# A change to a kernel

A Trainium2 kernel in raw Bass. Each change is traced through the code before it is run; then its result is given, and at the end why.

## The inputs

From the reference program:

~~~python
kernel_name = 'mk_flamingo_gated_d1_seqx_r4_9af99c'
~~~

The reference program's inputs, by name, type and shape:

~~~text
x: float32 [8, 256, 256]
ctx_1024: float32 [8, 120, 256]
g_xattn: float32 [1]
g_ffn: float32 [1]
L0_xattn_W: float32 [256, 256]
L0_xattn_b: float32 [256]
L0_ffn_expert_sel: float32 [64, 256]
L0_ffn_keys: float32 [64, 256, 128]
L0_ffn_values: float32 [64, 128, 256]
~~~

## The kernel

This version passes the check below. Parts that the changes do not touch are left out, as marked.

~~~python
from contextlib import ExitStack
import concourse.bass as bass
from concourse import mybir
from concourse.bass import ds
F32 = mybir.dt.float32
BF16 = mybir.dt.bfloat16
I32 = mybir.dt.int32
U32 = mybir.dt.uint32
ALU = mybir.AluOpType
ACT = mybir.ActivationFunctionType
AX = mybir.AxisListType
P = 128
EPS = 1e-5
TABLES = "natural_log_exp_and_others"
class At:
    def __init__(self, offset, register=None, step=0):
        self.offset, self.register, self.step = offset, register, step
    def __add__(self, n):
        return At(self.offset + n, self.register, self.step)
    def __sub__(self, n):
        return self + -n
    @property
    def value(self):
        return self.offset if self.register is None else self.register * self.step + self.offset
    def div(self, n):
        return At(self.offset // n, self.register, self.step // n)
    def mod(self, n):
        return self.offset % n
def after(engine, semaphore, count, each=1):
    if not isinstance(count, At):
        count = At(count)
    if count.register is None and count.offset <= 0:
        return
    engine.wait_ge(semaphore, count.value * each)
def flamingo_block(nc, x, ctx, g_xattn, g_ffn, w_q, b_q, expert_sel, keys, values, out):
    B, S, D = x.shape
    M = ctx.shape[1]
    E = expert_sel.shape[0]
    F = keys.shape[2]
    K = 4
    N = B * S
    C = D // P
    T = N // P
    TB = S // P
    MS = M + E
    OS = D + E
    W = D + 1
    Q = 4
    H = P // Q
    PITCH = P + N
    NOWHERE = float(1 << 20)
    FR = 2
    FE = 16
    RB = 5
    R = 10
    ALONE = 40
    MIXED = "eeqeeqeeeqeeqeeqe" * 2
    GROUPS = 2
    TILES = ALONE + len(MIXED)
    QUADS = MIXED.count("q")
    GE, GQ = (MIXED.count(kind) // GROUPS for kind in "eq")
    V = 2
    REST = 25
    RING = 3
    PAIRS = R // 2
    UNITS = N * K // H - Q * Q
    SPARE = Q * (QUADS + REST * V)
    PAIR = 2 * M
    PT = 2 * TB
    ADDED = (1, 3, 6, 8, 10, 13)
    LATE = 24
# ... lines 72 to 77 left out
    x_slots = nc.dram_tensor("x_slots", [E * PITCH, W], F32).ap()
    slot_blocks = x_slots.rearrange("(e b r) w -> e b (r w)", e=E, r=FR)
    y_rows = nc.dram_tensor("y_rows", [N * K, D], F32).ap()
    y_tiles = y_rows.rearrange("(t p k) d -> p t (k d)", p=P, k=K)
    with ExitStack() as stack:
        def sb(name, shape, dt=F32):
            return stack.enter_context(nc.sbuf_tensor(name, shape, dt))
        def sem(name):
            return stack.enter_context(nc.semaphore(name))
        bank = stack.enter_context(nc.psum_tensor("bank", [P, 8, 512], F32))
        keys_sb = sb("keys_sb", [P, E * C, F])
# ... lines 89 to 101 left out
        hidT = shared[:, 0:2 * RING * P].rearrange("p (u n) -> p u n", u=2 * RING)
# ... lines 103 to 110 left out
        result_at = by_place[:, 0:TILES + REST * V].bitcast(U32)
# ... lines 112 to 122 left out
        before = sb("before", [P, P], BF16)
# ... lines 124 to 164 left out
        alone_rows = sb("alone_rows", [1, ALONE], I32)
# ... lines 166 to 170 left out
        xg = rows[:, 0:R, :]
        y_sb = rows[:, R:2 * R, 0:D]
        xgT = xT
# ... lines 174 to 180 left out
        pSel, pBq = bank[:, 1, 256:256 + C * E], bank[:, 1, 0:C]
        def pT(i): return bank[:, i, :]
        def pH(i): return bank[:, (3, 6, 7)[i], 0:2 * P]
        def pY(i): return bank[:, 4 + i, :]
        def pSum(i): return bank[:, 6 + i, 0:D]
        end_ps, total_ps = bank[0:E, 5, 2 * UNITS:2 * UNITS + 1], bank[0:1, 5, 2 * UNITS + 4:2 * UNITS + 5]
# ... lines 187 to 202 left out
        p_R, p_picked, p_pos, p_row, p_rows = (sem(f"p_{n}") for n in ("R", "picked", "pos", "row", "rows"))
        scattered = [sem(f"scattered{i}") for i in range(RB)]
        padding_ok, padded, late_in = sem("padding_ok"), sem("padded"), sem("late_in")
        r_count, r_own, r_first, r_units, r_end, r_unit, r_block, r_table, gates_ok = (
            sem(n) for n in ("r_count", "r_own", "r_first", "r_units", "r_end", "r_unit", "r_block", "r_table",
                             "gates_ok"))
        xg_in = [sem(f"xg_in{i}") for i in range(PAIRS)]
        e_T, e_Tc, e_H, e_h, e_Y, e_y, e_at, e_keys, e_values = (
            sem(f"e_{n}") for n in ("T", "Tc", "H", "h", "Y", "y", "at", "keys", "values"))
        y_out = [sem(f"y_out{i}") for i in range(PAIRS)]
# ... lines 213 to 215 left out
        CONSTS = 11
        TABLE = 4
        block = stack.enter_context(nc.Block())
        def live(t):
            return 0 <= t < T
# ... lines 221 to 226 left out
        def unit_of_batch(b):
            return next(n for n, (first, last) in enumerate(units) if first <= b < last)
        def group_of_tile(t):
            return next(n for n, (first, last) in enumerate(groups) if first <= t < last)
        CONTEXT_T = {1: 1, 4: 2, 8: 3}
        CONTEXT_M = {0: 1, 2: 2, 5: 3, 9: 4}
        CONTEXT_BS = {1: 1, 3: 2, 6: 3, 10: 4}
        STAT_T = {1: 1, 3: 2, 6: 3, 10: 4}
        def ahead(t):
            return 0 <= t < 2
        def placed_in(s):
            return [t for t in (s - 3, s - 2) if live(t) and ahead(t) == (t == s - 2)]
        def kind_of(t):
            return "e" if t < ALONE else MIXED[t - ALONE] if t < TILES else "q"
        def expert_at(t):
            return sum(kind_of(s) == "e" for s in range(t))
        def quad_at(t):
            return sum(kind_of(s) == "q" for s in range(t))
        quad_tiles = [t for t in range(TILES) if kind_of(t) == "q"]
        def slots_in(p):
            def landed(pair):
                return sum(16 if kind_of(t) == "e" else 16 * Q for t in (2 * pair, 2 * pair + 1))
            return At(sum(landed(n) for n in range(p.mod(PAIRS), p.offset + 1, PAIRS)), p.register, 2 * 16 * Q)
        def rows_by(p):
            return min(2 * p + 1, p + 2, TILES // 2 - 1) + 1
        def hidden_by(p):
            return min(p + 1, TILES // 2 - 1) + 1
        def begun(by, p):
            return range(by(p - 1) if p else 0, by(p))
        def rest_used(eng):
            eng.wait_ge(r_table, TABLE)
            return nc.values_load_multi_w_load_instructions(
                used_i[0:1, 1:2], engines=[eng.engine], min_val=0, max_val=REST * V,
                skip_runtime_bounds_check_because="it follows from a sum over experts of ceil((count - P) / H)")[1][0]
        def block_experts(eng, quad, quads):
            experts = nc.values_load_multi_w_load_instructions(
                expert_of[0:1, ds((quad.value) * Q, Q * quads)], engines=[eng.engine], min_val=0, max_val=E - 1,
                skip_runtime_bounds_check_because="they are sums over one expert's number at most")[1]
            return [experts[Q * n:Q * n + Q] for n in range(quads)]
        def rest_turns(eng, turn, used):
            with eng.If(used > 0):
                with eng.Fori(0, REST // PAIRS) as i:
                    for n in range(PAIRS):
                        with eng.If(used > i * R + n * V):
                            turn(At(TILES // 2 + n, i, PAIRS), At(QUADS + n * V, i, R))
        @block.sync
        def _(sp):
            def context_in(n):
                b = slice(2 * n, 2 * n + 2)
                sp.dma_start(ctx_sb[:, b, 0:D], ctx[b].rearrange("b m d -> m b d")).then_inc(ctx_in[n], 16)
            def tokens_in(b):
                sp.dma_start(xs[:, TB * b:TB * (b + 1), :].rearrange("p s d -> p (s d)"),
                             x_batches[:, b, :]).then_inc(x_in[b], 16)
            context_in(0)
            tokens_in(0)
            sp.dma_start(wq_sb, w_q.rearrange("(c p) q -> p c q", p=P)).then_inc(wq_in, 16)
            tokens_in(1)
            for n in range(1, B // 2):
# ... lines 285 to 289 left out
            def weights(n):
                sp.dma_start(keys_sb[:, n * C:(n + 8) * C, :], k_src[:, n * C:(n + 8) * C, :]).then_inc(weights_in, 16)
                sp.dma_start(values_sb[:, n:n + 8, :], v_src[:, n:n + 8, :]).then_inc(weights_in, 16)
            for n in range(0, E - LATE, 8):
                weights(n)
            sp.wait_ge(padding_ok, 2)
            for e in range(0, E, FE):
                sp.dma_start(slot_blocks[e:e + FE, 0:P // FR, :].rearrange("e b w -> b e w"),
                             padding[P // 4:P - P // 4].rearrange("b (e w) -> b e w", e=1).broadcast_to([P // FR, FE, FR * W])
                             ).then_inc(padded, 16)
            def rows_at(table, count):
                return nc.values_load_multi_w_load_instructions(
                    table, engines=[sp.engine], min_val=0, max_val=E * PITCH - P,
                    skip_runtime_bounds_check_because="they are slots of the expert or the padding in front")[1]
            def buffer_free(p):
                after(sp, e_h, p - PAIRS + 1)
            def load_last(t, first):
                sp.dma_start(xg[:, t % R, :], x_slots[ds(first, P), :]).then_inc(xg_in[t % R // 2], 16)
            def load_blocks(t, firsts):
                for a, first in enumerate(firsts):
                    sp.dma_start(xg[a * H:(a + 1) * H, t % R, :], x_slots[ds(first, H), :]).then_inc(xg_in[t % R // 2], 16)
            def late_weights(n):
                if n % 3 == 0:
                    first = E - LATE + n // 3 * 4
                    sp.dma_start(keys_sb[:, first * C:(first + 4) * C, :], k_src[:, first * C:(first + 4) * C, :]
                                 ).then_inc(late_in, 16)
                else:
                    first = E - LATE + n // 3 * 4 + n % 3 * 2 - 2
                    sp.dma_start(values_sb[:, first:first + 2, :], v_src[:, first:first + 2, :]).then_inc(late_in, 16)
            def turn_alone(first):
                at_rows = rows_at(alone_rows[0:1, first:first + R], R)
                for u in range(R):
                    if u % 2 == 0:
                        buffer_free(At((first + u) // 2))
                    load_last(first + u, at_rows[u])
                    n = first + u - R
                    if n >= 0 and n % 3 < 2 and n // 3 * 2 + n % 3 < LATE // 4 * 3:
                        late_weights(n // 3 * 2 + n % 3)
            def group_mixed(n):
# ... lines 329 to 331 left out
                for t in range(ALONE + n * each, ALONE + (n + 1) * each):
# ... lines 333 to 337 left out
                    else:
                        load_blocks(t, at_rows[q:q + Q])
                        q += Q
            sp.wait_ge(r_first, 1)
            sp.wait_ge(padded, 16 * E // FE)
            sp.wait_ge(a_S, T)
            sp.wait_ge(a_O, T)
            for n in range(RB):
                sp.wait_ge(scattered[n], 16 * K * len(range(n, T, RB)))
            for first in range(0, ALONE, R):
                turn_alone(first)
            sp.wait_ge(r_first, 2)
            sp.wait_ge(r_table, 1)
            for n in range(GROUPS):
                group_mixed(n)
            used = rest_used(sp)
            def turn(p, quad):
                at_rows = rows_at(rest_rows[0:1, ds(((quad - QUADS).value) * Q, Q * V)], Q * V)
                buffer_free(p)
                for u in range(V):
                    load_blocks(p.offset * 2 + u, at_rows[Q * u:Q * u + Q])
            rest_turns(sp, turn, used)
            def written(p):
                sp.wait_ge(y_out[p % PAIRS], 2 * 16 * len(range(p % PAIRS, p + 1, PAIRS)))
            for p in range(TILES // 2 - PAIRS, TILES // 2):
                written(p)
            with sp.If(used > 0):
                for n in range(REST):
                    with sp.If(used > n * V):
                        written(TILES // 2 + n)
            sp.wait_ge(gates_ok, 1)
            for t in range(T):
                after(sp, yg_in[t % 4], t // 4, 16)
                sp.dma_start(yg[:, t, :], y_tiles[:, t, :]).then_inc(yg_in[t % 4], 16)
            sp.wait_ge(out_done, 16 * (B + 1))
        @block.gpsimd
        def _(pool):
            pool.memset(ident[:], 0.0).then_inc(ident_zero, 1)
            pool.wait_ge(ident_zero, 1)
            pool.affine_select(out=ident[:], in_=ident[:], compare_op=ALU.not_equal, fill=1.0, base=0,
                               pattern=[[-1, P]], channel_multiplier=1).then_inc(ident_ok, 1)
            pool.memset(eps_col[:], EPS).then_inc(consts_ok, 1)
            pool.memset(ones_bf[:], 1.0).then_inc(ones_ok, 1)
            def iota(out, pattern, base=0, channel_multiplier=0):
                return pool.iota(out, pattern=pattern, base=base, channel_multiplier=channel_multiplier,
                                 allow_small_or_imprecise_dtypes=True)
            iota(iota_f[:], [[1, UNITS]]).then_inc(consts_ok, 1)
            iota(region_bf[:, 0, :], [[N, E]]).then_inc(consts_ok, 1)
            iota(region_bf[:, 1, :], [[P, E]], base=P).then_inc(consts_ok, 1)
            pool.wait_ge(ones_ok, 1)
            pool.affine_select(out=before[:], in_=ones_bf[:], compare_op=ALU.is_gt, fill=0.0, base=0,
                               pattern=[[1, P]], channel_multiplier=-1).then_inc(consts_ok, 1)
# ... lines 390 to 400 left out
            for t in range(T):
                pool.wait_ge(p_rows, 2 * (t + 1))
                pool.wait_ge(p_pos, t + 1)
                for k in range(K):
                    pool.indirect_dma_start(
                        x_slots, bass.IndirectOffsetOnAxis(ap=pos_i[:, t * K + k:t * K + k + 1].bitcast(U32), axis=0),
                        rows[:, t % RB * K + k, :], None,
                        bounds_check=last_slot, oob_is_err=False).then_inc(scattered[t % RB], 16)
            def scatter_results(p):
                pool.wait_ge(e_y, p + 1)
                for t in (2 * p, 2 * p + 1):
                    pool.indirect_dma_start(
                        y_rows, bass.IndirectOffsetOnAxis(ap=result_at[:, t:t + 1], axis=0), y_sb[:, t % R, :], None,
                        bounds_check=last_result, oob_is_err=False).then_inc(y_out[p % PAIRS], 16)
            for p in range(TILES // 2):
                scatter_results(p)
# ... lines 417 to 421 left out
        def _(pe):
            def context_T(n):
                pe.wait_ge(ctx_in[n], 16)
                after(pe, c_Mc, n + 1 if n else 0)
                after(pe, c_B, n + 1 if n else 0)
                for c in range(C):
                    for b in range(2):
                        mm = pe.transpose(ctx_ps[:, c * PAIR + b * M:c * PAIR + (b + 1) * M],
                                          ctx_sb[:, 2 * n + b, c * P:(c + 1) * P], ident[0:M, 0:M])
                mm.then_inc(c_T, 1)
            def context_M(n):
                first, last = units[n]
                pe.wait_ge(c_Tc, first // 2 + 1)
                after(pe, c_Mc, n)
                at, width = first % 2 * M, (last - first) * M
                for cq in range(C):
                    for c in range(C):
                        mm = pe.matmul(ctx_ps[:, cq * PAIR + at:cq * PAIR + at + width],
                                       wq_sb[:, c, cq * P:(cq + 1) * P],
                                       ctxT[:, c, at:at + width], start=c == 0, stop=c == C - 1)
                mm.then_inc(c_M, 1)
            def context_B(n):
                first, last = units[n]
                pe.wait_ge(c_Tc, first // 2 + 1)
                after(pe, c_Bc, n)
                after(pe, c_Sc, n)
                at, width = first % 2 * M, (last - first) * M
                for c in range(C):
                    mm = pe.matmul(pBias[:, 0:width], col_sb[:, c, :], ctxT[:, c, at:at + width],
                                   start=c == 0, stop=c == C - 1)
                mm.then_inc(c_B, 1)
            def context_S(n):
                first, last = units[n]
                pe.wait_ge(c_Tc, first // 2 + 1)
                for b in range(first, last):
                    at = b % 2 * M
                    for c in range(C):
                        mm = pe.matmul(pCS[:, (b - first) * E:(b - first + 1) * E], ctxT[:, c, at:at + M],
                                       m_sb[:, c, 0, M:MS], start=c == 0, stop=c == C - 1)
                mm.then_inc(c_S, 1)
            def x_T(t):
                pe.wait_ge(x_in[t // TB], 16)
                after(pe, a_Tc, t)
                for c in range(C):
                    mm = pe.transpose(pX[:, c * P:(c + 1) * P], xs[:, t, c * P:(c + 1) * P], ident[:])
                mm.then_inc(a_T, 1)
            def stat_T(n):
                pe.wait_ge(a_std, n + 1)
                after(pe, a_stc, n)
                first, last = groups[n]
                for t in range(first, last):
                    mm = pe.transpose(pStat[:, (t - first) * P:(t - first + 1) * P], mv1[:, t, :], ident[:])
                mm.then_inc(a_st, 1)
            def choices(t, mask):
                for k in range(K):
                    mm = pe.matmul(rank_ps, mask[:], chosen[:, t % 4, k, :], start=False, stop=False,
                                   skip_group_check=True)
                return mm
# ... lines 480 to 499 left out
            def ranks(t):
                pe.wait_ge(b_hot, t + 1)
                after(pe, p_picked, t)
                if t == 0:
                    for n in range(2):
                        pe.matmul(rank_ps, ones_bf[0:1, :], region_bf[:, n, :], start=n == 0, stop=False,
                                  skip_group_check=True)
                else:
                    choices(t - 1, from_)
                choices(t, before).then_inc(p_R, 1)
# ... lines 510 to 524 left out
            def attended(t):
                b = t // TB
                pe.wait_ge(a_PTc, t + 1)
                pe.wait_ge(c_Sc, unit_of_batch(b) + 1)
                after(pe, a_x2, t)
                after(pe, b_u, t)
                pe.matmul(pO, probsT[:, t % 2, :], ctx_sb[:, b, :], start=True, stop=True).then_inc(a_O, 1)
# ... lines 532 to 570 left out
            pe.matmul(lead_ps, lead[:], unit_of[:], start=True, stop=True).then_inc(r_block, 1)
            pe.matmul(expert_ps, expert_col[:], unit_of[:], start=True, stop=True).then_inc(r_block, 1)
            pe.wait_ge(weights_in, 16 * 2 * (E - LATE) // 8)
            def slots_T(p, ring):
                after(pe, xg_in[p.mod(PAIRS)], slots_in(p))
                for u in range(2):
                    for c in range(C):
                        mm = pe.transpose(pT(ring)[:, u * D + c * P:u * D + (c + 1) * P],
                                          xg[:, 2 * p.mod(PAIRS) + u, c * P:(c + 1) * P], ident[:])
                mm.then_inc(e_T, 1)
            def hidden(u, ring, expert):
                for c in range(C):
                    mm = pe.matmul(pH(ring)[:, u * P:(u + 1) * P], keys_sb[:, expert * C + c, :],
                                   xgT[:, 2 * ring + u, c * P:(c + 1) * P], start=c == 0, stop=c == C - 1)
                return mm
            def hidden_quad(u, ring, quad):
                after(pe, e_keys, quad + 1, Q)
                for a in range(Q):
                    for c in range(C):
                        at = c * P + a * H
                        mm = pe.matmul(pH(ring)[:, u * P + a * H:u * P + (a + 1) * H],
                                       keys_now[quad.mod(2)][:, a, c * F:(c + 1) * F],
                                       xgT[:, 2 * ring + u, at:at + H], start=c == 0, stop=c == C - 1)
                return mm
            def result(u, ring, bank_of, expert):
                return pe.matmul(pY(bank_of)[:, u * D:(u + 1) * D], hidT[:, 2 * ring + u, :], values_sb[:, expert, :],
                                 start=True, stop=True)
            def result_quad(u, ring, bank_of, quad):
                after(pe, e_values, quad + 1, Q)
                for a in range(Q):
                    mm = pe.matmul(pY(bank_of)[a * H:(a + 1) * H, u * D:(u + 1) * D],
                                   hidT[:, 2 * ring + u, a * H:(a + 1) * H], values_now[:, quad.mod(2), a, :],
                                   start=True, stop=True, tile_position=(0, a * H))
                return mm
            pe.wait_ge(c_Mc, len(units))
            for n in range(8):
                pe.matmul(bank[:, 7, 0:D], ident[:], values_sb[:, 0, :], start=True, stop=True)
            pe.wait_ge(r_table, TABLE)
            for p in range(TILES // 2):
                for n in begun(rows_by, p):
                    slots_T(At(n), n % RING)
                for n in begun(hidden_by, p):
                    if n == ALONE // 2:
                        pe.wait_ge(late_in, 16 * 3 * LATE // 4)
                    pe.wait_ge(e_Tc, n + 1)
                    for u in range(2):
                        t = 2 * n + u
                        mm = (hidden(u, n % RING, expert_at(t)) if kind_of(t) == "e" else
                              hidden_quad(u, n % RING, At(quad_at(t))))
                    mm.then_inc(e_H, 1)
                pe.wait_ge(e_h, p + 1)
                after(pe, e_y, p - 1)
                for u in range(2):
                    t = 2 * p + u
                    mm = (result(u, p % RING, p % 2, expert_at(t)) if kind_of(t) == "e" else
                          result_quad(u, p % RING, p % 2, At(quad_at(t))))
                mm.then_inc(e_Y, 1)
            used = rest_used(pe)
            def turn(p, quad):
                slots_T(p, 0)
                after(pe, e_Tc, p + 1)
                for u in range(V):
                    mm = hidden_quad(u, 0, quad + u)
                mm.then_inc(e_H, 1)
                after(pe, e_h, p + 1)
                for u in range(V):
                    mm = result_quad(u, 0, 0, quad + u)
                mm.then_inc(e_Y, 1)
            rest_turns(pe, turn, used)
            pe.transpose(bank[0:M, 0, 0:P], ident[:, 0:M], ident[:]).then_inc(experts_done, 1)
            for n, t in enumerate(ADDED + (T - 1,)):
# ... lines 642 to 651 left out
        def _(act):
# ... lines 653 to 657 left out
            def context_T(n):
                act.wait_ge(c_T, n + 1)
                after(act, c_B, n + 1 if n else 0)
                after(act, c_S, n + 1 if n else 0)
                act.copy(ctxT.rearrange("p c m -> p (c m)"), ctx_ps).then_inc(c_Tc, 1)
            def context_M(n):
                first, last = units[n]
                act.wait_ge(c_M, n + 1)
                act.copy(m_sb[:, :, first:last, 0:M],
                         ctx_ps.rearrange("p (c b m) -> p c b m", c=C, b=2)[:, :, first % 2:first % 2 + last - first, :]
                         ).then_inc(c_Mc, 1)
            def context_B(n):
                first, last = units[n]
                act.wait_ge(c_B, n + 1)
                after(act, c_S, n + 1 if n else 0)
                act.copy(bias_sb[:, first * M:last * M], pBias[:, 0:(last - first) * M]).then_inc(c_Bc, 1)
            def context_S(n):
                first, last = units[n]
                act.wait_ge(c_S, n + 1)
                act.copy(ctx_sb[:, first:last, D:OS],
                         pCS.rearrange("p (b e) -> p b e", b=2)[:, 0:last - first, :]).then_inc(c_Sc, 1)
            def deviation(n):
                first, last = groups[n]
                act.wait_ge(a_var, last)
                act.activation(ln1[:, first:last], mv1[:, first:last, 1], ACT.Ln, bias=eps_col[:]).then_inc(a_ln, 1)
                act.wait_ge(a_ln, n + 1)
                act.activation(mv1[:, first:last, 1], ln1[:, first:last], ACT.Exp, scale=0.5).then_inc(a_std, 1)
            def stat_T(n):
                first, last = groups[n]
                act.wait_ge(a_st, n + 1)
                after(act, a_S, last - 2 * PT)
                at = first % (2 * PT)
                act.copy(statT[:, at:at + last - first, :].rearrange("p t n -> p (t n)"),
                         pStat[:, 0:(last - first) * P]).then_inc(a_stc, 1)
            def x_T(t):
                act.wait_ge(a_T, t + 1)
                after(act, a_S, t - 1)
                act.copy(xT[:, t % 2, :], pX).then_inc(a_Tc, 1)
# ... lines 696 to 710 left out
            def chances(t):
                act.wait_ge(b_u, t + 1)
                act.wait_ge(b_rstd, t + 1)
                after(act, b_score, t - 1)
                act.activation(odds[:, t % 2, :], logit[:, t % 2, :], ACT.Exp, scale=rstd2[:, t:t + 1]).then_inc(b_odds, 1)
                act.wait_ge(b_odds, t + 1)
                after(act, b_at, t - 1)
                act.activation(score[:, t % 2, :], odds[:, t % 2, :], ACT.Copy, bias=-1.0, scale=-1.0).then_inc(b_score, 1)
            def row_copies(t):
                n = t % RB * K
                act.wait_ge(p_row, t + 1)
                act.copy(rows[:, n:n + K, D:W],
                         result_row[:, t * K:(t + 1) * K].rearrange("p (k a) -> p k a", a=1)).then_inc(p_rows, 1)
                act.copy(rows[:, n + 1:n + K, 0:D],
                         rows[:, n:n + 1, 0:D].broadcast_to([P, K - 1, D])).then_inc(p_rows, 1)
            def deviation_behind(t):
                act.wait_ge(b_var, t + 1)
                act.activation(ln2[:, t:t + 1], mv2[:, t, 1:2], ACT.Ln, bias=eps_col[:]).then_inc(b_ln, 1)
                act.wait_ge(b_ln, t + 1)
                act.activation(rstd2[:, t:t + 1], ln2[:, t:t + 1], ACT.Exp, scale=-0.5).then_inc(b_rstd, 1)
            for s in range(T + 3):
# ... lines 732 to 756 left out
                if live(t):
# ... lines 758 to 761 left out
                    after(act, b_u, t - 1)
                    act.copy(own_dot[:, t % 2, :], pS[:, M:MS]).then_inc(b_own, 1)
                if live(s + 1):
                    x_T(s + 1)
# ... lines 766 to 773 left out
                t = s - 1
                if live(t) and not ahead(t):
                    deviation_behind(t)
            def rows_out(p, ring):
                after(act, e_T, p + 1)
                act.copy(xgT[:, 2 * ring:2 * ring + 2, :].rearrange("p u d -> p (u d)"), pT(ring)).then_inc(e_Tc, 1)
            def results_out(p, bank_of):
                after(act, e_Y, p + 1)
                after(act, y_out[p.mod(PAIRS)], p.div(PAIRS), 2 * 16)
                n = 2 * p.mod(PAIRS)
                act.copy(y_sb[:, n:n + 2, :], pY(bank_of).rearrange("p (u d) -> p u d", u=2)).then_inc(e_y, 1)
            for p in range(TILES // 2):
                for n in begun(rows_by, p):
                    rows_out(At(n), n % RING)
                results_out(At(p), p % 2)
            used = rest_used(act)
            def turn(p, quad):
                rows_out(p, 0)
                results_out(p, 0)
            rest_turns(act, turn, used)
            for b in range(B):
                for t in range(TB * b, TB * (b + 1)):
                    if t in ADDED:
                        act.wait_ge(y_sum, ADDED.index(t) + 1)
                        act.copy(xs[:, t, :], pSum(ADDED.index(t) % 2)).then_inc(y_added, 1)
                    if t == T - 1:
                        act.wait_ge(y_sum, len(ADDED) + 1)
                        act.copy(xs[:, t, D // 2:D], pSum(len(ADDED) % 2)[:, D // 2:D]).then_inc(y_added, 1)
                for part in ([slice(0, TB)] if b < B - 1 else [slice(0, 1), slice(1, TB)]):
                    tiles = range(TB * b + part.start, TB * b + part.stop)
                    for t in tiles:
# ... lines 805 to 808 left out
                        if t == T - 1:
                            act.wait_ge(y_added, len(ADDED) + 1)
                    act.dma_start(out_tiles[:, b, part, :], xs[:, tiles.start:tiles.stop, :]).then_inc(out_done, 16)
        @block.vector
        def _(dve):
            def stats_of_x(t):
                if t % TB == 0:
                    dve.wait_ge(x_in[t // TB], 16)
                dve.bn_stats(stats1[:, t, :], xs[:, t, :]).then_inc(a_stats, 1)
                dve.wait_ge(a_stats, t + 1)
                dve.bn_aggr(mv1[:, t, :], stats1[:, t, :]).then_inc(a_var, 1)
            def rstd_of_x(n):
                first, last = groups[n]
                dve.wait_ge(a_std, n + 1)
                dve.reciprocal(rstd1[:, first:last], mv1[:, first:last, 1]).then_inc(a_rstd, 1)
# ... lines 824 to 846 left out
            def picks(t):
                dve.wait_ge(p_R, t + 1)
                dve.tensor_tensor(picked[:, t % 2, :, :], chosen[:, t % 4, :, :],
                                  rank_ps.rearrange("p (a e) -> p a e", a=1).broadcast_to([P, K, E]),
                                  ALU.mult).then_inc(p_picked, 1)
            def places(t):
                dve.wait_ge(p_picked, t + 1)
                with nc.allow_low_precision(reason="one row number and zeros, added in float32 and exact"):
                    dve.tensor_reduce(pos_i[:, t * K:(t + 1) * K], picked[:, t % 2, :, :], AX.X, ALU.add).then_inc(p_pos, 1)
            def highest(t):
                group = group_of_tile(t)
                if t == groups[group][0]:
                    if t > 0:
                        rstd_of_x(group)
                    dve.wait_ge(a_rstd, group + 1)
                dve.wait_ge(a_S, t + 1)
                dve.tensor_reduce(top_dot[:, t:t + 1], pS[:, 0:M], AX.X, ALU.max, negate=True).then_inc(a_dot, 1)
                dve.wait_ge(a_dot, t + 1)
                dve.tensor_scalar(neg_max[:, t:t + 1], top_dot[:, t:t + 1], rstd1[:, t:t + 1], None,
                                  ALU.mult).then_inc(a_max, 1)
# ... lines 867 to 879 left out
            def best(t):
                dve.wait_ge(b_score, t + 1)
                dve.max(top[:, t, :], score[:, t % 2, :]).then_inc(b_top, 1)
            def best_at(t):
                dve.wait_ge(b_top, t + 1)
                dve.max_index(top_at[:, t % 2, :], top[:, t, :], score[:, t % 2, :]).then_inc(b_at, 1)
            def choose(t):
                dve.wait_ge(b_at, t + 1)
                after(dve, p_R, t - 2)
                dve.tensor_tensor(chosen[:, t % 4, :, :],
                                  iota_f[:, 0:E].rearrange("p (a e) -> p a e", a=1).broadcast_to([P, K, E]),
                                  top_at[:, t % 2, 0:K].rearrange("p (k a) -> p k a", a=1).broadcast_to([P, K, E]),
                                  ALU.is_equal).then_inc(b_hot, 1)
            def row(t):
                n = t % RB * K
                dve.wait_ge(b_rstd, t + 1)
                after(dve, scattered[t % RB], t // RB, 16 * K)
                dve.tensor_scalar(rows[:, n, 0:D], xs[:, t, :], mv2[:, t, 0:1], rstd2[:, t:t + 1],
                                  ALU.subtract, ALU.mult).then_inc(p_row, 1)
# ... lines 899 to 943 left out
            def own(*instructions):
                for ins in instructions:
                    ins.then_inc(r_own, 1)
                counted[0] += len(instructions)
                dve.wait_ge(r_own, counted[0])
            dve.wait_ge(r_count, 1)
            dve.tensor_scalar(alone_rows[:], rank_ps[0:1, 0:ALONE], float(-P), None, ALU.add).then_inc(r_first, 1)
            dve.tensor_scalar(mixed_rows[:, :, 0:GE], rank_ps[0:1, ALONE:E].rearrange("p (n u) -> p n u", u=GE),
                              float(-P), None, ALU.add).then_inc(r_first, 1)
            own(dve.tensor_tensor(on_diag[:], rank_ps[0:E, :], ident[0:E, 0:E], ALU.mult))
            own(dve.tensor_reduce(end_at[:], on_diag[:], AX.X, ALU.add))
# ... lines 955 to 970 left out
            dve.tensor_scalar(mixed_rows[:, :, GE:], row_f[:, 0:Q * QUADS].rearrange("p (n a) -> p n a", a=Q * GQ), 0.0,
                              None, ALU.max).then_inc(r_table, 1)
            dve.tensor_scalar(rest_rows[:, 0:UNITS - Q * QUADS], row_f[:, Q * QUADS:UNITS], 0.0, None,
                              ALU.max).then_inc(r_table, 1)
            dve.tensor_copy(expert_of[:, 0:UNITS], expert_ps).then_inc(r_table, 1)
            own(dve.tensor_scalar(used_i[:, 0:1], turns_i[:, 0:1], Q.bit_length() - 1, None, ALU.logical_shift_right))
            dve.tensor_scalar(used_i[:, 1:2], used_i[:, 0:1], float(-QUADS), 0.0, ALU.add, ALU.max).then_inc(r_table, 1)
            own(dve.reciprocal(gate, top[:, :, 0:K]),
                dve.tensor_scalar(gate_neg[:], gate_tanh[:, 1:2], -1.0, None, ALU.mult))
            def relu(p, ring):
                after(dve, e_H, p + 1)
                dve.tensor_scalar(hidT[:, 2 * ring:2 * ring + 2, :].rearrange("p u n -> p (u n)"), pH(ring), 0.0, None,
                                  ALU.max).then_inc(e_h, 1)
            def keep_places(p):
                after(dve, xg_in[p.mod(PAIRS)], slots_in(p))
                n = 2 * p.mod(PAIRS)
                dve.tensor_copy(result_at[:, ds(p.value * 2, 2)].rearrange("p (u a) -> p u a", a=1),
                                xg[:, n:n + 2, D:W]).then_inc(e_at, 1)
            def keys_out(quad, experts):
                for a, expert in enumerate(experts):
                    dve.tensor_copy(keys_now[quad.mod(2)][:, a, :],
                                    keys_sb[:, ds(expert * C, C), :].rearrange("p c f -> p (c f)")).then_inc(e_keys, 1)
            def values_out(quad, experts):
                for a, expert in enumerate(experts):
                    dve.tensor_copy(values_now[:, quad.mod(2), a, :],
                                    values_sb[:, ds(expert, 1), :].rearrange("p a n -> p (a n)")).then_inc(e_values, 1)
            experts = []
            for p in range(TILES // 2):
                for n in range(GROUPS):
                    if p == quad_tiles[n * GQ] // 2 - 4:
                        if n == 0:
                            dve.wait_ge(weights_in, 16 * 2 * (E - LATE) // 8)
                            dve.wait_ge(late_in, 16 * 3 * LATE // 4)
                            dve.wait_ge(r_table, TABLE)
                        experts += block_experts(dve, At(n * GQ), GQ)
                for n in begun(rows_by, p):
                    keep_places(At(n))
                for n in begun(hidden_by, p):
                    relu(At(n), n % RING)
                for quad, t in enumerate(quad_tiles):
                    if t // 2 == p + 4:
                        keys_out(At(quad), experts[quad])
                    if t // 2 == p + 2:
                        if quad >= 2:
                            dve.wait_ge(e_Y, quad_tiles[quad - 2] // 2 + 1)
                        values_out(At(quad), experts[quad])
            used = rest_used(dve)
            def turn(p, quad):
                experts = block_experts(dve, quad, V)
                keep_places(p)
                for u in range(V):
                    keys_out(quad + u, experts[u])
                after(dve, e_Y, p)
                for u in range(V):
                    values_out(quad + u, experts[u])
                relu(p, 0)
            rest_turns(dve, turn, used)
            dve.tensor_scalar(gate, gate, gate_neg[:, 0:1], None, ALU.mult).then_inc(gates_ok, 1)
            dve.wait_ge(gates_ok, 1)
            dve.wait_ge(experts_done, 1)
# ... lines 1031 to 1034 left out
            def combine(parts):
                n = mixed[0]
                for k in range(K):
                    for u, (t, at) in enumerate(parts):
                        after(dve, y_mixed, n + len(parts) * (k - 1) + u + 1)
                        dve.scalar_tensor_tensor(
                            out=xs[:, t, at], in0=yg[:, t, k * D + at.start:k * D + at.stop],
                            scalar=gate[:, t, k:k + 1], in1=xs[:, t, at], op0=ALU.mult, op1=ALU.add).then_inc(y_mixed, 1)
                mixed[0] = n + len(parts) * K
# ... lines 1044 to 1052 left out
_INS = ["x", "ctx_1024", "g_xattn", "g_ffn", "L0_xattn_W", "L0_xattn_b", "L0_ffn_expert_sel",
        "L0_ffn_keys", "L0_ffn_values"]
def kernel(**inputs):
# ... lines 1056 to 1060 left out
    for name in _INS:
        a = np.ascontiguousarray(inputs[name])
        arrays[f"in_{name}"] = a
        args.append(nc.dram_tensor(f"in_{name}", a.shape, mybir.dt.from_np(a.dtype), kind="ExternalInput").ap())
    out = nc.dram_tensor("out", arrays["in_x"].shape, F32, kind="ExternalOutput").ap()
# ... lines 1066 to 1068 left out
~~~

## The check

Each version is built for the chip and then run in the instruction-level simulator with its race detector on. The run must end, and the outputs must be finite and agree with the reference within bounds. A version can fail by a data race, a semaphore race, a deadlock, NaN or inf, wrong values, a read of memory that it has not written, or a refusal by the build. The simulator fills memory that was never written with NaN and refuses most reads of bytes that still belong to an earlier tile. The race detector takes semaphore waits and drains, with what follows from them, as order. Queue order serves between TensorE's matmuls and transposes, except in the row-tile case below; on another engine it does not order a compute instruction's write after an earlier compute instruction's read, whatever the distance. It also counts as data races, when nothing orders them, two engines on one PSUM bank and 32-partition quadrant, reads included; two matmuls from different row tiles of one tiling mode into one bank and quadrant; and two Pool instructions in which different Q7 cores both read or both write the same 16 partitions, the cores being counted from each operand's start partition. A wait on an engine's compute instruction covers its earlier compute instructions. Most reads of SBUF or PSUM bytes last written under another tensor's name are refused, padding included.

## Change 1, to the kernel above

~~~diff
--- before.py
+++ after.py
@@ -206,7 +206,7 @@
         r_count, r_own, r_first, r_units, r_end, r_unit, r_block, r_table, gates_ok = (
             sem(n) for n in ("r_count", "r_own", "r_first", "r_units", "r_end", "r_unit", "r_block", "r_table",
                              "gates_ok"))
-        xg_in = [sem(f"xg_in{i}") for i in range(PAIRS)]
+        xg_in, first_in = [sem(f"xg_in{i}") for i in range(PAIRS)], sem("first_in")
         e_T, e_Tc, e_H, e_h, e_Y, e_y, e_at, e_keys, e_values = (
             sem(f"e_{n}") for n in ("T", "Tc", "H", "h", "Y", "y", "at", "keys", "values"))
         y_out = [sem(f"y_out{i}") for i in range(PAIRS)]
@@ -245,14 +245,16 @@
         quad_tiles = [t for t in range(TILES) if kind_of(t) == "q"]
         def slots_in(p):
             def landed(pair):
-                return sum(16 if kind_of(t) == "e" else 16 * Q for t in (2 * pair, 2 * pair + 1))
+                return sum(16 if kind_of(t) == "e" else 16 * Q for t in (2 * pair, 2 * pair + 1) if t)
             return At(sum(landed(n) for n in range(p.mod(PAIRS), p.offset + 1, PAIRS)), p.register, 2 * 16 * Q)
         def rows_by(p):
-            return min(2 * p + 1, p + 2, TILES // 2 - 1) + 1
+            return min(2 * p + 2, p + 3, TILES // 2) if p >= 0 else 1
         def hidden_by(p):
-            return min(p + 1, TILES // 2 - 1) + 1
+            return min(p + 1 + (p > 1), TILES // 2)
+        def parts_of(p):
+            return [slice(0, 1), slice(1, 2)] if p == 0 else [slice(0, 2)]
         def begun(by, p):
-            return range(by(p - 1) if p else 0, by(p))
+            return range(by(p - 1) if p or by is rows_by else 0, by(p))
         def rest_used(eng):
             eng.wait_ge(r_table, TABLE)
             return nc.values_load_multi_w_load_instructions(
@@ -302,9 +304,9 @@
                     table, engines=[sp.engine], min_val=0, max_val=E * PITCH - P,
                     skip_runtime_bounds_check_because="they are slots of the expert or the padding in front")[1]
             def buffer_free(p):
-                after(sp, e_h, p - PAIRS + 1)
+                after(sp, e_h, p - PAIRS + 1, 2)
             def load_last(t, first):
-                sp.dma_start(xg[:, t % R, :], x_slots[ds(first, P), :]).then_inc(xg_in[t % R // 2], 16)
+                sp.dma_start(xg[:, t % R, :], x_slots[ds(first, P), :]).then_inc(xg_in[t % R // 2] if t else first_in, 16)
             def load_blocks(t, firsts):
                 for a, first in enumerate(firsts):
                     sp.dma_start(xg[a * H:(a + 1) * H, t % R, :], x_slots[ds(first, H), :]).then_inc(xg_in[t % R // 2], 16)
@@ -316,8 +318,8 @@
                 else:
                     first = E - LATE + n // 3 * 4 + n % 3 * 2 - 2
                     sp.dma_start(values_sb[:, first:first + 2, :], v_src[:, first:first + 2, :]).then_inc(late_in, 16)
-            def turn_alone(first):
-                at_rows = rows_at(alone_rows[0:1, first:first + R], R)
+            def turn_alone(first, at_rows=None):
+                at_rows = at_rows or rows_at(alone_rows[0:1, first:first + R], R)
                 for u in range(R):
                     if u % 2 == 0:
                         buffer_free(At((first + u) // 2))
@@ -342,9 +344,11 @@
             sp.wait_ge(padded, 16 * E // FE)
             sp.wait_ge(a_S, T)
             sp.wait_ge(a_O, T)
+            first_rows = rows_at(alone_rows[0:1, 0:R], R)
             for n in range(RB):
                 sp.wait_ge(scattered[n], 16 * K * len(range(n, T, RB)))
-            for first in range(0, ALONE, R):
+            turn_alone(0, first_rows)
+            for first in range(R, ALONE, R):
                 turn_alone(first)
             sp.wait_ge(r_first, 2)
             sp.wait_ge(r_table, 1)
@@ -407,8 +411,9 @@
                         rows[:, t % RB * K + k, :], None,
                         bounds_check=last_slot, oob_is_err=False).then_inc(scattered[t % RB], 16)
             def scatter_results(p):
-                pool.wait_ge(e_y, p + 1)
                 for t in (2 * p, 2 * p + 1):
+                    if p == 0 or t % 2 == 0:
+                        pool.wait_ge(e_y, t + 1 if p == 0 else 2 * (p + 1))
                     pool.indirect_dma_start(
                         y_rows, bass.IndirectOffsetOnAxis(ap=result_at[:, t:t + 1], axis=0), y_sb[:, t % R, :], None,
                         bounds_check=last_result, oob_is_err=False).then_inc(y_out[p % PAIRS], 16)
@@ -571,13 +576,16 @@
             pe.matmul(lead_ps, lead[:], unit_of[:], start=True, stop=True).then_inc(r_block, 1)
             pe.matmul(expert_ps, expert_col[:], unit_of[:], start=True, stop=True).then_inc(r_block, 1)
             pe.wait_ge(weights_in, 16 * 2 * (E - LATE) // 8)
-            def slots_T(p, ring):
-                after(pe, xg_in[p.mod(PAIRS)], slots_in(p))
-                for u in range(2):
+            def slots_T(p, ring, part=slice(0, 2)):
+                if part.start == 0 and part.stop == 1:
+                    pe.wait_ge(first_in, 16)
+                else:
+                    after(pe, xg_in[p.mod(PAIRS)], slots_in(p))
+                for u in range(part.start, part.stop):
                     for c in range(C):
                         mm = pe.transpose(pT(ring)[:, u * D + c * P:u * D + (c + 1) * P],
                                           xg[:, 2 * p.mod(PAIRS) + u, c * P:(c + 1) * P], ident[:])
-                mm.then_inc(e_T, 1)
+                mm.then_inc(e_T, part.stop - part.start)
             def hidden(u, ring, expert):
                 for c in range(C):
                     mm = pe.matmul(pH(ring)[:, u * P:(u + 1) * P], keys_sb[:, expert * C + c, :],
@@ -606,36 +614,44 @@
             for n in range(8):
                 pe.matmul(bank[:, 7, 0:D], ident[:], values_sb[:, 0, :], start=True, stop=True)
             pe.wait_ge(r_table, TABLE)
-            for p in range(TILES // 2):
-                for n in begun(rows_by, p):
-                    slots_T(At(n), n % RING)
-                for n in begun(hidden_by, p):
-                    if n == ALONE // 2:
-                        pe.wait_ge(late_in, 16 * 3 * LATE // 4)
-                    pe.wait_ge(e_Tc, n + 1)
-                    for u in range(2):
-                        t = 2 * n + u
-                        mm = (hidden(u, n % RING, expert_at(t)) if kind_of(t) == "e" else
-                              hidden_quad(u, n % RING, At(quad_at(t))))
-                    mm.then_inc(e_H, 1)
-                pe.wait_ge(e_h, p + 1)
-                after(pe, e_y, p - 1)
-                for u in range(2):
+            def hidden_rows(n, part):
+                if n == ALONE // 2:
+                    pe.wait_ge(late_in, 16 * 3 * LATE // 4)
+                pe.wait_ge(e_Tc, 2 * n + part.stop)
+                for u in range(part.start, part.stop):
+                    t = 2 * n + u
+                    mm = (hidden(u, n % RING, expert_at(t)) if kind_of(t) == "e" else
+                          hidden_quad(u, n % RING, At(quad_at(t))))
+                mm.then_inc(e_H, part.stop - part.start)
+            def results(p, part):
+                pe.wait_ge(e_h, 2 * p + part.stop)
+                after(pe, e_y, 2 * (p - 1))
+                for u in range(part.start, part.stop):
                     t = 2 * p + u
                     mm = (result(u, p % RING, p % 2, expert_at(t)) if kind_of(t) == "e" else
                           result_quad(u, p % RING, p % 2, At(quad_at(t))))
-                mm.then_inc(e_Y, 1)
+                mm.then_inc(e_Y, part.stop - part.start)
+            for part in parts_of(0):
+                slots_T(At(0), 0, part)
+            for p in range(TILES // 2):
+                for n in begun(hidden_by, p):
+                    for part in parts_of(n):
+                        hidden_rows(n, part)
+                for n in begun(rows_by, p):
+                    slots_T(At(n), n % RING)
+                for part in parts_of(p):
+                    results(p, part)
             used = rest_used(pe)
             def turn(p, quad):
                 slots_T(p, 0)
-                after(pe, e_Tc, p + 1)
+                after(pe, e_Tc, p + 1, 2)
                 for u in range(V):
                     mm = hidden_quad(u, 0, quad + u)
-                mm.then_inc(e_H, 1)
-                after(pe, e_h, p + 1)
+                mm.then_inc(e_H, 2)
+                after(pe, e_h, p + 1, 2)
                 for u in range(V):
                     mm = result_quad(u, 0, 0, quad + u)
-                mm.then_inc(e_Y, 1)
+                mm.then_inc(e_Y, 2)
             rest_turns(pe, turn, used)
             pe.transpose(bank[0:M, 0, 0:P], ident[:, 0:M], ident[:]).then_inc(experts_done, 1)
             for n, t in enumerate(ADDED + (T - 1,)):
@@ -774,18 +790,30 @@
                 t = s - 1
                 if live(t) and not ahead(t):
                     deviation_behind(t)
-            def rows_out(p, ring):
-                after(act, e_T, p + 1)
-                act.copy(xgT[:, 2 * ring:2 * ring + 2, :].rearrange("p u d -> p (u d)"), pT(ring)).then_inc(e_Tc, 1)
-            def results_out(p, bank_of):
-                after(act, e_Y, p + 1)
+            def rows_out(p, ring, part=slice(0, 2)):
+                if part.stop == 1:
+                    act.wait_ge(e_T, 1)
+                else:
+                    after(act, e_T, p + 1, 2)
+                act.copy(xgT[:, 2 * ring + part.start:2 * ring + part.stop, :].rearrange("p u d -> p (u d)"),
+                         pT(ring)[:, part.start * D:part.stop * D]).then_inc(e_Tc, part.stop - part.start)
+            def results_out(p, bank_of, part=slice(0, 2)):
+                if part.stop == 1:
+                    act.wait_ge(e_Y, 1)
+                else:
+                    after(act, e_Y, p + 1, 2)
                 after(act, y_out[p.mod(PAIRS)], p.div(PAIRS), 2 * 16)
                 n = 2 * p.mod(PAIRS)
-                act.copy(y_sb[:, n:n + 2, :], pY(bank_of).rearrange("p (u d) -> p u d", u=2)).then_inc(e_y, 1)
+                act.copy(y_sb[:, n + part.start:n + part.stop, :],
+                         pY(bank_of)[:, part.start * D:part.stop * D].rearrange("p (u d) -> p u d", d=D)
+                         ).then_inc(e_y, part.stop - part.start)
+            for part in parts_of(0):
+                rows_out(At(0), 0, part)
             for p in range(TILES // 2):
                 for n in begun(rows_by, p):
                     rows_out(At(n), n % RING)
-                results_out(At(p), p % 2)
+                for part in parts_of(p):
+                    results_out(At(p), p % 2, part)
             used = rest_used(act)
             def turn(p, quad):
                 rows_out(p, 0)
@@ -977,15 +1005,22 @@
             dve.tensor_scalar(used_i[:, 1:2], used_i[:, 0:1], float(-QUADS), 0.0, ALU.add, ALU.max).then_inc(r_table, 1)
             own(dve.reciprocal(gate, top[:, :, 0:K]),
                 dve.tensor_scalar(gate_neg[:], gate_tanh[:, 1:2], -1.0, None, ALU.mult))
-            def relu(p, ring):
-                after(dve, e_H, p + 1)
-                dve.tensor_scalar(hidT[:, 2 * ring:2 * ring + 2, :].rearrange("p u n -> p (u n)"), pH(ring), 0.0, None,
-                                  ALU.max).then_inc(e_h, 1)
-            def keep_places(p):
-                after(dve, xg_in[p.mod(PAIRS)], slots_in(p))
-                n = 2 * p.mod(PAIRS)
-                dve.tensor_copy(result_at[:, ds(p.value * 2, 2)].rearrange("p (u a) -> p u a", a=1),
-                                xg[:, n:n + 2, D:W]).then_inc(e_at, 1)
+            def relu(p, ring, part=slice(0, 2)):
+                if part.stop == 1:
+                    dve.wait_ge(e_H, 1)
+                else:
+                    after(dve, e_H, p + 1, 2)
+                dve.tensor_scalar(hidT[:, 2 * ring + part.start:2 * ring + part.stop, :].rearrange("p u n -> p (u n)"),
+                                  pH(ring)[:, part.start * P:part.stop * P], 0.0, None,
+                                  ALU.max).then_inc(e_h, part.stop - part.start)
+            def keep_places(p, part=slice(0, 2)):
+                if part.stop == 1:
+                    dve.wait_ge(first_in, 16)
+                else:
+                    after(dve, xg_in[p.mod(PAIRS)], slots_in(p))
+                n, each = 2 * p.mod(PAIRS) + part.start, part.stop - part.start
+                dve.tensor_copy(result_at[:, ds(p.value * 2 + part.start, each)].rearrange("p (u a) -> p u a", a=1),
+                                xg[:, n:n + each, D:W]).then_inc(e_at, each)
             def keys_out(quad, experts):
                 for a, expert in enumerate(experts):
                     dve.tensor_copy(keys_now[quad.mod(2)][:, a, :],
@@ -1003,16 +1038,19 @@
                             dve.wait_ge(late_in, 16 * 3 * LATE // 4)
                             dve.wait_ge(r_table, TABLE)
                         experts += block_experts(dve, At(n * GQ), GQ)
+                for n in begun(hidden_by, p):
+                    for part in parts_of(n):
+                        if n == 0:
+                            keep_places(At(0), part)
+                        relu(At(n), n % RING, part)
                 for n in begun(rows_by, p):
                     keep_places(At(n))
-                for n in begun(hidden_by, p):
-                    relu(At(n), n % RING)
                 for quad, t in enumerate(quad_tiles):
                     if t // 2 == p + 4:
                         keys_out(At(quad), experts[quad])
                     if t // 2 == p + 2:
                         if quad >= 2:
-                            dve.wait_ge(e_Y, quad_tiles[quad - 2] // 2 + 1)
+                            dve.wait_ge(e_Y, quad_tiles[quad - 2] // 2 * 2 + 2)
                         values_out(At(quad), experts[quad])
             used = rest_used(dve)
             def turn(p, quad):
@@ -1020,7 +1058,7 @@
                 keep_places(p)
                 for u in range(V):
                     keys_out(quad + u, experts[u])
-                after(dve, e_Y, p)
+                after(dve, e_Y, p, 2)
                 for u in range(V):
                     values_out(quad + u, experts[u])
                 relu(p, 0)
~~~

### Trace

1. The diff in order:
 - `first_in` is a new semaphore.
 - `slots_in` leaves tile 0 out of its count.
 - `rows_by`, `hidden_by` and `begun` shift the pipeline's lead. `parts_of(0)` splits pair 0 into two single tiles.
 - `buffer_free` counts `e_h` in twos. `load_last` sends tile 0's completion to `first_in`.
 - `turn_alone` may take rows loaded earlier, and SP loads `first_rows` before the `scattered` waits.
 - `scatter_results` waits on `e_y` in tiles.
 - On PE, `slots_T`, `hidden_rows` and `results` take a part and increment by its size. They touch banks 0-2 (`pT`), 3/6/7 (`pH`) and 4/5 (`pY`).
 - On ACT, `rows_out` and `results_out` take parts.
 - On DVE, `relu` and `keep_places` take parts, their order changes, and the `e_Y` counts double.

2. DMA counts. Tile 0 gives `first_in` 16 and tile 1 gives `xg_in[0]` 16. For p=0, `slots_in` is 16. For p=5 it is 16+32=48, and tiles 10 and 11 bring `xg_in[0]` to 48. For p=1 it is 32 on `xg_in[1]`. In the rest turns each pair adds 2*16*Q=128 on the register, as the step says. The counts agree.

3. Loop ranges. `rows_by(-1)` is 1, `rows_by(0)`=min(2,3)=2, `rows_by(1)`=min(4,4)=4, `rows_by(2)`=5, `rows_by(3)`=6. So pair 0 goes in front, then 1; 2,3; 4; 5. `hidden_by(0)`=1, (1)=2, (2)=4, (3)=5. So hidden runs 0; 1; 2,3; 4. TILES is 40+34=74, so there are 37 pairs and both ranges end at 37. Every pair appears once.

4. Can this order hang? At p=0 PE does slots 0 in two parts, hidden 0 in two parts, slots 1, then results 0. ACT does rows 0 in two parts, rows 1, then results 0. DVE does places and relu for tile 0, the same for tile 1, then places 1. At p=1 `hidden_rows(1)` waits for `e_Tc` 4, which `rows_out(1)` gives after `e_T` 4 from slots 1, issued at p=0. At p=2 hidden 2 and 3 wait for `e_Tc` 6 and 8, from rows 2 and 3, which ACT issues at p=1 before results 1. No cycle appears there.

5. Are whole ring slots reused safely? Slots 3 at p=1 overwrites bank 0, after hidden 0 waited `e_Tc` 2. Slots 5 at p=3 overwrites bank 2, after hidden 2 waited `e_Tc` 6. Hidden 3 at p=2 overwrites bank 3, after `results(0)` waited `e_h` 2. Results 2 rewrites bank 4 after `after(pe, e_y, 2 * (p - 1))`, which is 2, both copies of pair 0. `rows_out(3)` rewrites `xgT` slots 0-1 after `e_T` 8, and PE's slots 3 follows hidden 0, so that wait covers the reads. In the steady loop these hold.

6. `buffer_free(5)` now waits for `e_h` 2, meaning both relus of pair 0. In DVE order `keep_places(0, part)` stands before `relu(0, part)`, and later pairs also have places before relu: pair 3 at p=1 against p=2, pair 4 at p=2 against p=3. Since the wait covers earlier DVE instructions, the `xg` reads are done before the overwrite.

7. Within pair 0, are the two halves of one PSUM bank kept apart between engines? `pT(0)` is `bank[:, 0, :]`, all 512 columns, and each half has D=256 columns, so both are in bank 0. PE transposes tile 0 into columns 0:256 with `mm.then_inc(e_T, part.stop - part.start)`, giving `e_T`=1. ACT then passes `act.wait_ge(e_T, 1)` and copies `pT(ring)[:, part.start * D:part.stop * D]` out of bank 0. PE's next instructions are the second part's transposes, writing columns 256:512 of the same bank over 128 partitions. Their only added wait is `after(pe, xg_in[p.mod(PAIRS)], slots_in(p))`, that is `xg_in[0]` ≥ 16.

8. Could that wait order PE behind the ACT copy? `xg_in[0]` is raised by SP's load of tile 1, issued right after tile 0's with `buffer_free` only for even u and with no wait on `e_Tc`. SP depends on nothing that ACT does after the tile 0 transpose. PE's first wait on `e_Tc` is in `hidden_rows`, after both slot parts. So ACT's read of bank 0 and PE's write of bank 0 have no order either way: `e_T`=1 orders only the first half before the read. The Trainium skill's page on PSUM says a collision goes by bank and quadrant, disjoint columns included, and that the rule is to guard by bank. The check counts the same.

9. The same form recurs with `pH(0)`, bank 3, columns 0:256. `hidden_rows(0, slice(0,1))` raises `e_H` to 1 and DVE's `relu` reads bank 3. PE's second part waits only `pe.wait_ge(e_Tc, 2)`, which ACT's second copy gives without any DVE step. DVE reading and PE writing bank 3 are unordered.

10. In bank 4, `results(0, slice(0,1))` raises `e_Y` to 1 and ACT copies columns 0:256. The second part waits `e_h` ≥ 2, given by DVE's second relu, which depends on `e_H` and not on that copy. A third unordered pair.

11. Remaining places. `first_rows` is loaded after `sp.wait_ge(r_first, 1)`, the wait for the DVE write of `alone_rows`. `scatter_results(0)` waits `e_y` 1 then 2, later pairs 2*(p+1), matching ACT's increments. `values_out` waits `quad_tiles[quad-2] // 2 * 2 + 2`, twice the old count. New operands are slices of legal ones. `group_mixed` is partly left out, and nothing here rests on it.

12. Weighing: counts, ring reuse and progress hold, and the values would probably be right. The split of pair 0 inside one bank is unordered on every schedule, first met in bank 0 between ACT's copy and PE's second transposes, then banks 3 and 4. The forecast is a data race of the PSUM bank kind.

Verdict before the run: it fails with a data race (chance of passing: 4 in 100).

### Result

The version failed with a data race.

~~~text
PsumBankConflict: PSUM bank conflict (core 0): Activation READ(bank) and the earlier PE WRITE(bank) both use PSUM bank 0, partitions 0-31, and nothing orders them: the earlier instruction is PE instruction #347 and engine Activation is only synchronized with PE instructions through #345.
Prior Instruction I-2505 :  PE Matmult out=[dt.float32@bank_set+384:[[4096, 128], [1, 128]]] in=[dt.float32@ident_set:[[128, 128], [1, 128]], dt.float32@rows_set+385:[[5140, 128], [1, 128]]] start_tensor_calc=True stop_tensor_calc=True is_transpose=True tile_size=(128, 128) tile_position=(0, 0)  update:S[e_T]++1
Current Instruction I-3994 : ACT TensorCopy wait:S[e_T]>=1 out=[dt.float32@xT_set:[[1536, 128], [1, 256]]] in=[dt.float32@bank_set:[[4096, 128], [1, 256]]]  update:S[e_Tc]++1
~~~

## Trying a fix

Steps 7 and 8 found it: PE #347 is tile 1's last transpose (`bank`+384), while ACT's `e_T` ≥ 1 covers only #345. Steps 9 and 10 name its twins in banks 3 and 4. PE's second parts must wait for the first copies: `e_Tc`, `e_h`, `e_y`.

~~~diff
--- before.py
+++ after.py
@@ -578,4 +578,5 @@
             pe.wait_ge(weights_in, 16 * 2 * (E - LATE) // 8)
             def slots_T(p, ring, part=slice(0, 2)):
+                after(pe, e_Tc, part.start)
                 if part.start == 0 and part.stop == 1:
                     pe.wait_ge(first_in, 16)
@@ -619,4 +620,5 @@
                     pe.wait_ge(late_in, 16 * 3 * LATE // 4)
                 pe.wait_ge(e_Tc, 2 * n + part.stop)
+                after(pe, e_h, part.start)
                 for u in range(part.start, part.stop):
                     t = 2 * n + u
@@ -626,4 +628,5 @@
             def results(p, part):
                 pe.wait_ge(e_h, 2 * p + part.stop)
+                after(pe, e_y, part.start)
                 after(pe, e_y, 2 * (p - 1))
                 for u in range(part.start, part.stop):
~~~

Only pair 0's second part has `part.start` 1, so each added wait asks for count 1, given by ACT's or DVE's first-half read of that bank; elsewhere `after` returns at 0. Those reads need only PE's first part, plus slots 1 for ACT's results, all issued earlier, so no cycle forms. The split and the new lead stay. A hidden fault in left-out lines or the shifted loop order remains possible, but the printed counts hold. Chance of passing: 88 in 100.

The patched version passed the check.

The pass bears out the one cause in all three banks together; no hunk was tested alone, and the patched version was not run on a chip. The waits cure the fault, giving up any overlap of tile 1's PE work with tile 0's copy or relu in each stage. In the forecast "need only" leaves out `first_in`: DVE's relu follows `keep_places`'s wait for it, a count that PE has already waited for.

## Why change 1 failed

The deciding rule is in the Trainium skill's PSUM page and in the check: two engines on one bank and quadrant need an order, even at disjoint columns. In the kernel before the change one increment followed both tiles of a pair, so the reader of each bank started after PE's last write there for that pair. By that page a chip is harmed too whenever the accesses overlap: collision error, mostly wrong read data.

The trace in hindsight. The forecast was right. Steps 7 and 8 decided it, and the message confirms their pair in bank 0.

The pairs that steps 9 and 10 name, bank 3 against DVE and bank 4 against ACT, were not reported: the message names one pair only. The code supports both. The patched version orders all three pairs.

To carry over. When one PSUM handoff is split into parts with a semaphore increment each, check whether the producer's next part writes the bank and quadrant that the consumer of the first part may still be reading, with no wait that orders the two; disjoint columns do not separate them.
